# A change to a kernel

A Trainium2 kernel in Tile for eight cores. Each change is traced through the code before it is run; then its result is given, and at the end why.

## The inputs

From the reference program:

~~~python
kernel_name = 'mk_decoder_preln_d1_seqx_r4_1216a4'
~~~

The reference program's inputs, by name, type and shape, before any split over the cores:

~~~text
x: bfloat16 [4, 1024, 256]
ctx_1024: bfloat16 [4, 77, 256]
L0_attn_Wq: bfloat16 [256, 256]
L0_attn_bq: bfloat16 [256]
L0_attn_Wk: bfloat16 [256, 256]
L0_attn_bk: bfloat16 [256]
L0_attn_Wv: bfloat16 [256, 256]
L0_attn_bv: bfloat16 [256]
L0_attn_Wo: bfloat16 [256, 256]
L0_attn_bo: bfloat16 [256]
L0_attn_orf: bfloat16 [64, 16]
L0_xattn_Wq: bfloat16 [256, 256]
L0_xattn_bq: bfloat16 [256]
L0_xattn_Wk: bfloat16 [256, 256]
L0_xattn_bk: bfloat16 [256]
L0_xattn_Wv: bfloat16 [256, 256]
L0_xattn_bv: bfloat16 [256]
L0_xattn_Wo: bfloat16 [256, 256]
L0_xattn_bo: bfloat16 [256]
L0_ffn_gate_w: bfloat16 [16, 256]
L0_ffn_w_gate_up: bfloat16 [16, 256, 256]
L0_ffn_w_down: bfloat16 [16, 128, 256]
L0_ffn_shared_w_gate: bfloat16 [704, 256]
L0_ffn_shared_w_up: bfloat16 [704, 256]
L0_ffn_shared_w_down: bfloat16 [256, 704]
L0_ffn_shared_gate_w: bfloat16 [1, 256]
~~~

## The kernel

This version passes the check below.

~~~python
from contextlib import ExitStack
import concourse.bass as bass
import concourse.tile as tile
from concourse import mybir
from concourse.libnrt import ArmIdentity
from concourse.kernels.custom_comms.operand import get_peer_info
BF = mybir.dt.bfloat16
F32 = mybir.dt.float32
U32 = mybir.dt.uint32
ALU = mybir.AluOpType
ACTF = mybir.ActivationFunctionType
AX = mybir.AxisListType
POOL = mybir.EngineType.Pool
SP = mybir.EngineType.SP
NT = 4
GROUPS = [list(range(8))]
def input_shard_spec():
    return {
        "x": (("core_a", "core_b"), "hbm", None),
        "ctx_1024": (("core_a", "core_b"), None, None),
    }
def kernel(tc, ins, outs):
    nc = tc.nc
    comm = ExitStack()
    consts = tc.sbuf_pool(name="consts", bufs=1)
    work = tc.sbuf_pool(name="work", bufs=2)
    psum = tc.psum_pool(name="psum", bufs=2)
    dram = tc.tile_pool(name="dram", bufs=1, space=bass.MemoryType.DRAM)
    with consts as cp, work as wp, psum as pp, dram as dp, tc.manual_schedule():
        _body(tc, nc, ins, outs[0], comm, cp, wp, pp, dp)
def _body(tc, nc, ins, out, comm, cp, wp, pp, dp):
    def const(shape, dt, name):
        return cp.tile(shape, dt, name=name)
    def mmps(name="mm"):
        return pp.tile([128, 512], F32, name=name, tag="mm", bufs=4)
    def trps(name="tr"):
        return pp.tile([128, 1024], BF, name=name, tag="mm", bufs=4)
    def axps(name="ax"):
        return pp.tile([128, 512], F32, name=name, tag="aux", bufs=2)
    def axtr(name="axt"):
        return pp.tile([128, 1024], BF, name=name, tag="aux", bufs=2)
    resb = [pp.tile([128, 2, 256], F32, name=f"res{k}", tag=f"res{k}", bufs=1) for k in range(2)]
    def res(t):
        return resb[t % 2][:, t // 2, :]
    def mm(o, lhsT, rhs, start, stop=True):
        nc.tensor.matmul(o, lhsT=lhsT, rhs=rhs, start=start, stop=stop, skip_group_check=True)
    x_sb = const([128, NT, 256], BF, "x_sb")
    xin = ins["x"].rearrange("b n d -> (b n) d").rearrange("(t p) d -> p t d", p=128)
    def load_w(name, eng):
        t = const([128, 2, 256], BF, "w_" + name)
        eng.dma_start(t[:], ins[name].rearrange("(c p) i -> p c i", p=128))
        return t
    def load_col(name, eng):
        t = const([128, 2], BF, "c_" + name)
        eng.dma_start(t[:], ins[name].rearrange("(c p) -> p c", p=128))
        return t
    def load_row_b(name, eng):
        t = const([128, 256], BF, "r_" + name)
        eng.dma_start(t[:], ins[name].rearrange("(o n) -> o n", o=1).broadcast_to([128, 256]))
        return t
    nc.sync.dma_start(x_sb[:, 0:2, :], xin[:, 0:2, :])
    nc.scalar.dma_start(x_sb[:, 2:4, :], xin[:, 2:4, :])
    orf_n = const([64, 16], BF, "orf_n")
    nc.scalar.dma_start(orf_n[:], ins["L0_attn_orf"][:, :])
    nc.scalar.preload_act_table_set("natural_log_exp_and_others")
    wk_n = load_w("L0_attn_Wk", nc.sync)
    wv_n = load_w("L0_attn_Wv", nc.sync)
    bk_c = load_col("L0_attn_bk", nc.scalar)
    wq_n = load_w("L0_attn_Wq", nc.sync)
    bq_c = load_col("L0_attn_bq", nc.sync)
    bv_b = load_row_b("L0_attn_bv", nc.sync)
    wo_n = load_w("L0_attn_Wo", nc.sync)
    xwk = load_w("L0_xattn_Wk", nc.sync)
    ctx = const([77, 256], BF, "ctx")
    nc.sync.dma_start(ctx[:], ins["ctx_1024"].rearrange("b n d -> (b n) d"))
    xbk_c = load_col("L0_xattn_bk", nc.sync)
    xbv_c = load_col("L0_xattn_bv", nc.sync)
    xwv = load_w("L0_xattn_Wv", nc.sync)
    xwo = load_w("L0_xattn_Wo", nc.sync)
    xwq = load_w("L0_xattn_Wq", nc.sync)
    bo_b = load_row_b("L0_attn_bo", nc.sync)
    xbq_c = load_col("L0_xattn_bq", nc.sync)
    xbo_b = load_row_b("L0_xattn_bo", nc.sync)
    gw_n = const([17, 256], BF, "gw_n")
    nc.sync.dma_start(gw_n[0:16, :], ins["L0_ffn_gate_w"][:, :])
    nc.sync.dma_start(gw_n[16:17, :], ins["L0_ffn_shared_gate_w"][:, :])
    def load_sh(name):
        t = const([128, 6, 256], BF, "s_" + name)
        src = ins[name]
        nc.sync.dma_start(t[:, 0:5, :], src[0:640, :].rearrange("(c p) i -> p c i", p=128))
        nc.sync.dma_start(t[0:64, 5, :], src[640:704, :])
        return t
    sg_n = load_sh("L0_ffn_shared_w_gate")
    su_n = load_sh("L0_ffn_shared_w_up")
    sd_n = const([128, 2, 704], BF, "sd_n")
    nc.sync.dma_start(sd_n[:], ins["L0_ffn_shared_w_down"].rearrange("(c p) f -> p c f", p=128))
    wgu = []
    wdn = []
    for g in range(4):
        t = const([128, 4, 2, 256], BF, f"wgu{g}")
        nc.sync.dma_start(
            t[:].rearrange("p e k f -> p (e k) f"),
            ins["L0_ffn_w_gate_up"][4 * g : 4 * g + 4].rearrange("e (k p) f -> p (e k) f", p=128),
        )
        wgu.append(t)
        t = const([128, 4, 256], BF, f"wdn{g}")
        nc.sync.dma_start(t[:], ins["L0_ffn_w_down"][4 * g : 4 * g + 4].rearrange("e f d -> f e d"))
        wdn.append(t)
    ones_b = const([128, 512], BF, "ones_b")
    nc.vector.memset(ones_b[:], 1.0)
    ones_f = const([128, 128], F32, "ones_f")
    nc.vector.memset(ones_f[:], 1.0)
    nhalf = const([128, 2], F32, "nhalf")
    nc.vector.memset(nhalf[:], -0.5)
    eps = const([128, 1], F32, "eps")
    nc.vector.memset(eps[:], 1e-5)
    ident = const([128, 128], BF, "ident")
    nc.gpsimd.affine_select(ident[:], ones_b[:, 0:128], pattern=[[-1, 128]], compare_op=ALU.is_equal, fill=0.0, base=0, channel_multiplier=1)
    pidx = const([128, 1], mybir.dt.int32, "pidx")
    nc.gpsimd.iota(pidx[:], pattern=[[0, 1]], base=0, channel_multiplier=1)
    pbit = const([128, 1], mybir.dt.int32, "pbit")
    nc.vector.tensor_scalar(pbit[:], pidx[:], 16, None, op0=ALU.bitwise_and)
    bm = const([128, 2], F32, "bm")
    nc.vector.tensor_scalar(bm[:, 1:2], pbit[:], 0.0625, None, op0=ALU.mult)
    nc.vector.tensor_scalar(bm[:, 0:1], bm[:, 1:2], -1.0, 1.0, op0=ALU.mult, op1=ALU.add)
    idf = const([128, 128], F32, "idf")
    nc.gpsimd.affine_select(idf[:], ones_f[:], pattern=[[-1, 128]], compare_op=ALU.is_equal, fill=0.0, base=0, channel_multiplier=1)
    pm = const([128, 2], F32, "pm")
    nc.gpsimd.affine_select(pm[:, 0:1], ones_f[:, 0:1], pattern=[[0, 1]], compare_op=ALU.is_ge, fill=0.0, base=63, channel_multiplier=-1)
    nc.gpsimd.affine_select(pm[:, 1:2], ones_f[:, 0:1], pattern=[[0, 1]], compare_op=ALU.is_ge, fill=0.0, base=-64, channel_multiplier=1)
    vaug = const([128, NT, 16, 17], BF, "vaug")
    nc.gpsimd.memset(vaug[:].rearrange("p t h d -> p (t h) d")[:, :, 16:17], 1.0)
    iot = const([128, 16], F32, "iot")
    nc.gpsimd.iota(iot[:], pattern=[[1, 16]], base=0, channel_multiplier=0, allow_small_or_imprecise_dtypes=True)
    gbuf = [const([128, 8, 256], BF, f"gbuf{t}") for t in range(NT)]
    def clear(eng, t):
        eng.memset(gbuf[t][:].rearrange("p r d -> p (r d)"), 0.0)
    bkf = const([128, 2], F32, "bkf")
    bqf = const([128, 2], F32, "bqf")
    clear(nc.gpsimd, 0)
    nc.gpsimd.tensor_copy(bkf[:], bk_c[:])
    nc.gpsimd.tensor_copy(bqf[:], bq_c[:])
    clear(nc.gpsimd, 1)
    xbkf = const([128, 2], F32, "xbkf")
    nc.gpsimd.tensor_copy(xbkf[:], xbk_c[:])
    xbvf = const([128, 2], F32, "xbvf")
    nc.gpsimd.tensor_copy(xbvf[:], xbv_c[:])
    clear(nc.gpsimd, 2)
    clear(nc.gpsimd, 3)
    bm_b = bm[:].rearrange("p (h o) -> p h o", o=1).broadcast_to([128, 2, 64])
    nbd = const([128, 2, 64], BF, "nbd")
    nc.vector.tensor_scalar(nbd[:], bm_b, -0.125, None, op0=ALU.mult)
    warm = axps("warm")
    def warm_up(n):
        for k in range(n):
            mm(warm[:], ones_b[:, 0:128], ones_b[:], True)
    def transposes_w(w, alloc):
        ps = alloc()
        for i in range(2):
            for o in range(2):
                nc.tensor.transpose(ps[:, i * 256 + o * 128 : i * 256 + (o + 1) * 128], w[:, o, i * 128 : (i + 1) * 128], ident[:])
        return ps
    def evac(name, shape, ps, fn):
        t = const(shape, BF, name)
        fn(t[:], ps)
        return t
    def evac_w(name, ps, fn):
        t = const([128, 2, 256], BF, name)
        fn(t[:].rearrange("p c o -> p (c o)"), ps[:, 0:512])
        return t
    vcopy, acopy = nc.vector.tensor_copy, nc.scalar.copy
    def ln_stats(srcs):
        n = len(srcs)
        mv = wp.tile([128, n, 2], F32, name="mv", bufs=4)
        sts = [wp.tile([128, 6], F32, name="st", bufs=8) for _ in srcs]
        for k, s in enumerate(srcs):
            nc.vector.bn_stats(sts[k][:], s)
        for k in range(n):
            nc.vector.bn_aggr(mv[:, k, :], sts[k][:])
        return mv
    def ln_rstd_act(mv):
        lv = wp.tile([128, 2], F32, name="lv", bufs=4)
        nc.scalar.activation(lv[:], mv[:, :, 1], ACTF.Ln, bias=eps[:])
        rs = wp.tile([128, 2], F32, name="rs", bufs=4)
        nc.scalar.activation(rs[:], lv[:], ACTF.Exp, scale=-0.5)
        return rs
    def ln_rstd_pow(mv):
        ve = wp.tile([128, 2], F32, name="ve", bufs=4)
        nc.vector.tensor_scalar(ve[:], mv[:, :, 1], 1e-5, None, op0=ALU.add)
        rs = wp.tile([128, 2], F32, name="rs", bufs=4)
        nc.gpsimd.tensor_tensor(rs[:], ve[:], nhalf[:], op=ALU.pow)
        return rs
    def norm_v(dst, src, mv, rs, k):
        nc.vector.tensor_scalar(dst, src, mv[:, k, 0:1], rs[:, k : k + 1], op0=ALU.subtract, op1=ALU.mult)
    xT1 = const([128, 2, 512], BF, "xT1")
    warm_up(7)
    pwk = transposes_w(wk_n, trps)
    mvs = [ln_stats([x_sb[:, 0, :], x_sb[:, 1, :]])]
    rss = [ln_rstd_act(mvs[0])]
    mvs.append(ln_stats([x_sb[:, 2, :], x_sb[:, 3, :]]))
    rss.append(ln_rstd_act(mvs[1]))
    orep = const([64, 8, 16], BF, "orep")
    vcopy(orep[:], orf_n[:].rearrange("m (o d) -> m o d", o=1).broadcast_to([64, 8, 16]))
    wkT = evac_w("wkT", pwk, acopy)
    warm_up(3)
    tp = axtr()
    nc.tensor.transpose(tp[:, 0:64], orep[:].rearrange("m h d -> m (h d)"), ident[0:64, 0:64])
    pwv = transposes_w(wv_n, trps)
    orT = const([128, 64], F32, "orT")
    xps = []
    for g in range(2):
        xn = wp.tile([128, 2, 256], BF, name="xn", bufs=2)
        for k in range(2):
            norm_v(xn[:, k, :], x_sb[:, 2 * g + k, :], mvs[g], rss[g], k)
        ps = trps()
        for tt in range(2):
            for c in range(2):
                nc.tensor.transpose(ps[:, c * 256 + tt * 128 : c * 256 + (tt + 1) * 128], xn[:, tt, c * 128 : (c + 1) * 128], ident[:])
        xps.append(ps)
        if g == 0:
            acopy(xT1[:, :, 0:256], ps[:, 0:512].rearrange("p (c n) -> p c n", c=2))
            wvT = evac_w("wvT", pwv, acopy)
    vcopy(xT1[:, :, 256:512], xps[1][:, 0:512].rearrange("p (c n) -> p c n", c=2))
    nc.vector.tensor_scalar(orT[:], tp[:, 0:64], 0.5, None, op0=ALU.mult)
    obd = const([128, 2, 64], BF, "obd")
    nc.vector.tensor_tensor(obd[:], orT[:].rearrange("p (o m) -> p o m", o=1).broadcast_to([128, 2, 64]), bm_b, op=ALU.mult)
    obd2 = obd[:].rearrange("p h m -> p (h m)")
    nbd2 = nbd[:].rearrange("p h m -> p (h m)")
    kT = const([128, 2, 512], BF, "kT")
    k2T = const([128, 2, 512], BF, "k2T")
    qT = const([128, 2, 512], BF, "qT")
    q2T = const([128, 2, 512], BF, "q2T")
    kp = [mmps(f"kp{c}") for c in range(2)]
    for g in range(2):
        gs = slice(g * 256, (g + 1) * 256)
        for c in range(2):
            for i in range(2):
                mm(kp[c][:, gs], wkT[:, i, c * 128 : (c + 1) * 128], xT1[:, i, gs], g == 0 and i == 0, i == 1)
    nc.scalar.activation(kT[:, 0, :], kp[0][:], ACTF.Identity, bias=bkf[:, 0:1])
    nc.vector.tensor_scalar(kT[:, 1, :], kp[1][:], bkf[:, 1:2], None, op0=ALU.add)
    nc.vector.tensor_tensor(k2T[:, 0, :], kT[:, 0, :], kT[:, 0, :], op=ALU.mult)
    nc.scalar.activation(k2T[:, 1, :], kT[:, 1, :], ACTF.Square)
    vp = [resb[h][:].rearrange("p t d -> p (t d)") for h in range(2)]
    for h in range(2):
        for tt in range(2):
            t = 2 * h + tt
            for i in range(2):
                mm(vp[h][:, tt * 256 : (tt + 1) * 256], xT1[:, i, t * 128 : (t + 1) * 128], wvT[:, i, :], tt == 0 and i == 0, i == 1)
        nc.vector.tensor_tensor(
            vaug[:, 2 * h : 2 * h + 2, :, 0:16], vp[h].rearrange("p (t h d) -> p t h d", t=2, h=16),
            bv_b[:].rearrange("p (o h d) -> p o h d", o=1, h=16).broadcast_to([128, 2, 16, 16]), op=ALU.add,
        )
    kphi = const([128, 2, 4, 4, 128], BF, "kphi")
    kvp = axps("kvp")
    def k_feat(ps, p, rgs, cts):
        for c, tt in cts:
            ts = slice((2 * p + tt) * 128, (2 * p + tt + 1) * 128)
            for k, (a, b) in enumerate(((kT, obd2), (k2T, nbd2))):
                for rg in rgs:
                    rs = slice(32 * rg, 32 * rg + 32)
                    q = (2 * c + tt) * 128
                    mm(ps[rg][:, q : q + 128], a[rs, c, ts], b[rs, :], c == 0 and tt == 0 and k == 0, k == 1)
    def k_exp(ps, p, rg):
        nc.scalar.activation(kphi[:, p, rg, :, :].rearrange("p q m -> p (q m)"), ps[rg][:], ACTF.Exp)
    def kv_sum(p, rg):
        for tt in range(2):
            for c in range(2):
                j = 4 * c + rg
                mm(kvp[:, j * 34 : (j + 1) * 34], kphi[:, p, rg, 2 * c + tt, :],
                   vaug[:, 2 * p + tt, 2 * j : 2 * j + 2, :].rearrange("p h d -> p (h d)"), False, p == 1 and tt == 1)
    eps6 = [const([128, 128], BF, f"eps6{k}") for k in range(2)]
    nc.gpsimd.memset(eps6[0][:], 9.98377799987793e-07)
    nc.gpsimd.memset(eps6[1][:], 1e-06 - 9.98377799987793e-07)
    def kv_eps(k):
        for t in range(NT):
            mm(kvp[:, 0:272], eps6[k][:], vaug[:, t, :, :].rearrange("p h d -> p (h d)"), k == 0 and t == 0, False)
    kv_mine = const([128, 272], BF, "kv_mine")
    def heads(ap, c, hh):
        return ap.rearrange("p (j h d) -> p j h d", j=8, h=2)[:, 4 * c : 4 * c + 4, hh, :]
    def kv_fold(c):
        for hh in range(2):
            nc.vector.tensor_scalar(heads(kv_mine[:], c, hh), heads(kvp[:, 0:272], c, hh), pm[:, hh : hh + 1], None, op0=ALU.mult)
    def q_proj(c):
        qp = resb[c][:].rearrange("p t d -> p (t d)")
        for i in range(2):
            mm(qp, wqT[:, i, c * 128 : (c + 1) * 128], xT1[:, i, :], i == 0, i == 1)
        nc.vector.tensor_scalar(qT[:, c, :], qp, bqf[:, c : c + 1], None, op0=ALU.add)
        nc.vector.tensor_tensor(q2T[:, c, :], qT[:, c, :], qT[:, c, :], op=ALU.mult)
    def transposes_2(wa, wb):
        ps = axtr()
        for k, wn in enumerate((wa, wb)):
            for i in range(2):
                for o in range(2):
                    q = k * 512 + i * 256 + o * 128
                    nc.tensor.transpose(ps[:, q : q + 128], wn[:, o, i * 128 : (i + 1) * 128], ident[:])
        return ps
    def evac_2(name, ps, fn):
        t = const([128, 2, 2, 256], BF, name)
        fn(t[:].rearrange("p k c o -> p (k c o)"), ps[:])
        return t[:, 0], t[:, 1]
    CT = [(0, 0), (0, 1), (1, 0), (1, 1)]
    kps = [mmps(f"kps{rg}") for rg in range(4)]
    k_feat(kps, 0, range(4), CT)
    pwq = axtr()
    for i in range(2):
        for o in range(2):
            nc.tensor.transpose(pwq[:, i * 256 + o * 128 : i * 256 + (o + 1) * 128], wq_n[:, o, i * 128 : (i + 1) * 128], ident[:])
    for c in range(2):
        nc.tensor.transpose(pwq[:, 512 + c * 128 : 512 + c * 128 + 77], ctx[:, c * 128 : (c + 1) * 128], ident[0:77, 0:77])
    wqT = evac_w("wqT", pwq, vcopy)
    ctxT = evac("ctxT", [128, 2, 77], pwq[:, 512:768].rearrange("p (c n) -> p c n", c=2)[:, :, 0:77], vcopy)
    kpt = [None] * 4
    for rg in range(4):
        k_exp(kps, 0, rg)
        kpt[rg] = mmps(f"kpt{rg}")
        k_feat(kpt, 1, [rg], CT)
        if rg in (1, 2):
            q_proj(rg - 1)
    w = {}
    for rg in range(4):
        k_exp(kpt, 1, rg)
    px = transposes_2(wo_n, xwk)
    woT, xwkT = evac_2("wT2", px, vcopy)
    kv_eps(0)
    kv_eps(1)
    for rg in range(4):
        kv_sum(0, rg)
    px = transposes_2(xwv, xwo)
    for rg in range(4):
        kv_sum(1, rg)
    kv_fold(0)
    kv_fold(1)
    xwvT, w["xwoT"] = evac_2("wT3", px, vcopy)
    kv_peer = const([128, 272], BF, "kv_peer")
    cc = comm.enter_context(tc.collective(replica_groups=GROUPS, shared_outs=[kv_peer[:]] + [g[:] for g in gbuf], sems=1 + NT))
    sems = cc.sems
    for arm in tc.SwitchCoreId([POOL], n=128):
        base = arm.logical - arm.logical % 8
        rank = arm.logical % 8
        dst = _arm_of(base + (rank ^ 1))
        info = get_peer_info(arm.pa, dst.pa)
        cc.remote_dma(kv_peer[:], kv_mine[:], remote_sem=sems[NT], pid=info.peer_pid, routing_id=info.peer_routing_id, dma_engine_mask=info.peer_dma_mask)
        cc.wait_inc(sems[NT], info.peer_dma_mask.bit_count(), acquire=[kv_peer[:]])
    qphi = [const([128, 4, 2, 256], BF, f"qphi{g}") for g in range(2)]
    qps = [None, None]
    def q_feat(g):
        gs = slice(g * 256, (g + 1) * 256)
        qps[g] = [mmps(f"qps{rg}") for rg in range(4)]
        for c in range(2):
            for k, (a, b) in enumerate(((qT, obd2), (q2T, nbd2))):
                for rg in range(4):
                    rs = slice(32 * rg, 32 * rg + 32)
                    mm(qps[g][rg][:, c * 256 : (c + 1) * 256], b[rs, :], a[rs, c, gs], c == 0 and k == 0, k == 1)
    def q_exp(g, rg):
        nc.scalar.activation(qphi[g][:, rg, :, :].rearrange("p c n -> p (c n)"), qps[g][rg][:], ACTF.Exp)
    q_feat(0)
    for rg in range(4):
        q_exp(0, rg)
    q_feat(1)
    for rg in range(4):
        q_exp(1, rg)
    def p_split(nm, wT, bias):
        ps = axps()
        hi = const([128, 2, 77], BF, nm + "h")
        lo = const([128, 2, 77], BF, nm + "l")
        for o in range(2):
            for i in range(2):
                mm(ps[:, o * 128 : o * 128 + 77], wT[:, i, o * 128 : (o + 1) * 128], ctxT[:, i, :], o == 0 and i == 0, i == 1)
        f = const([128, 2, 77], F32, nm + "f")
        for o in range(2):
            nc.vector.tensor_scalar(f[:, o, :], ps[:, o * 128 : o * 128 + 77], bias[:, o : o + 1], None, op0=ALU.add)
        nc.gpsimd.tensor_copy(hi[:], f[:])
        nc.gpsimd.tensor_tensor(lo[:], f[:], hi[:], op=ALU.subtract)
        w[nm] = (hi, lo)
    def p_mT():
        ps = axps()
        for o in range(2):
            for k in range(2):
                for c in range(2):
                    mm(ps[:, o * 128 : o * 128 + 77], xwq[:, c, o * 128 : (o + 1) * 128], w["xk"][k][:, c, :], o == 0 and c == 0 and k == 0, c == 1 and k == 1)
        for k in range(2):
            for c in range(2):
                mm(ps[0:1, 256:333], xbq_c[:, c : c + 1], w["xk"][k][:, c, :], False, c == 1 and k == 1)
        w["mT"] = evac("mT", [128, 2, 77], ps[:, 0:256].rearrange("p (c n) -> p c n", c=2)[:, :, 0:77], vcopy)
        w["kb"] = evac("kb", [1, 77], ps[0:1, 256:333], vcopy)
    def p_gT():
        ps = axtr()
        for c in range(2):
            nc.tensor.transpose(ps[:, c * 32 : c * 32 + 17], gw_n[:, c * 128 : (c + 1) * 128], ident[0:17, 0:17])
        w["gT"] = evac("gT", [128, 2, 17], ps[:, 0:64].rearrange("p (c n) -> p c n", c=2)[:, :, 0:17], vcopy)
    p_split("xk", xwkT, xbkf)
    p_split("xv", xwvT, xbvf)
    for t in range(NT):
        mm(res(t), ident[:], x_sb[:, t, :], t < 2, False)
        mm(res(t), ident[:], bo_b[:], False, False)
    def p_sh(wn, dst, i, fn, alloc=axtr):
        ps = alloc()
        for o in range(6):
            m = 128 if o < 5 else 64
            nc.tensor.transpose(ps[:, o * 128 : o * 128 + m], wn[0:m, o, i * 128 : (i + 1) * 128], ident[0:m, 0:m])
        fn(dst[:, i, :], ps[:, 0:704])
    sgT = const([128, 2, 704], BF, "sgT")
    suT = const([128, 2, 704], BF, "suT")
    sdT = const([128, 6, 256], BF, "sdT")
    p_sh(sg_n, sgT, 0, vcopy)
    p_sh(sg_n, sgT, 1, vcopy)
    p_mT()
    p_gT()
    kvt = const([128, 272], BF, "kvt")
    nc.vector.tensor_tensor(kvt[:], kv_mine[:], kv_peer[:], op=ALU.add)
    kve = const([128, 272], BF, "kve")
    nc.vector.tensor_scalar(kve[:], kvt[:], 1e-6, None, op0=ALU.mult)
    st = [{}, {}]
    sig = [const([128, 2], F32, f"sig{g}") for g in range(2)]
    cbb = [const([128, 16, 256], BF, f"cbb{g}") for g in range(2)]
    xT3 = [None, None]
    def tt_s(tt):
        return slice(tt * 128, (tt + 1) * 128)
    def c1(g, alloc):
        s = st[g]
        s["nd"] = []
        for tt in range(2):
            ps = alloc("nd")
            for j in range(8):
                mm(ps[:, j * 34 : (j + 1) * 34], qphi[g][:, j % 4, j // 4, tt_s(tt)], kvt[:, j * 34 : (j + 1) * 34], j == 0, False)
            mm(ps[:, 0:272], ones_b[:, 0:128], kve[:], False, True)
            s["nd"].append(ps)
    def c2(g, tts=(0, 1)):
        s = st[g]
        if 0 in tts:
            s["at"] = wp.tile([128, 2, 16, 16], BF, name="at", bufs=2)
        for tt in tts:
            nd = s["nd"][tt][:, 0:272].rearrange("p (h d) -> p h d", h=16)
            rd = wp.tile([128, 16, 1], F32, name="rd", bufs=2)
            nc.vector.reciprocal(rd[:], nd[:, :, 16:17])
            nc.vector.tensor_tensor(s["at"][:, tt], nd[:, :, 0:16], rd[:].broadcast_to([128, 16, 16]), op=ALU.mult)
    def c3(g):
        s = st[g]
        tp = trps()
        for tt in range(2):
            for c in range(2):
                nc.tensor.transpose(tp[:, c * 256 + tt * 128 : c * 256 + (tt + 1) * 128], s["at"][:, tt].rearrange("p h d -> p (h d)")[:, c * 128 : (c + 1) * 128], ident[:])
        s["atp"] = tp
    def c3e(g, fn):
        s = st[g]
        tp = s["atp"]
        s["atT"] = wp.tile([128, 2, 256], BF, name="atT", bufs=2)
        fn(s["atT"][:].rearrange("p c n -> p (c n)"), tp[:, 0:512])
    def c4(g):
        s = st[g]
        for tt in range(2):
            for c in range(2):
                mm(res(2 * g + tt), s["atT"][:, c, tt_s(tt)], woT[:, c, :], False, c == 1)
    def l1(g):
        st[g]["mv"] = ln_stats([res(2 * g), res(2 * g + 1)])
    def l2(g, pow_):
        st[g]["rs"] = (ln_rstd_pow if pow_ else ln_rstd_act)(st[g]["mv"])
    def l3(g):
        s = st[g]
        nm = wp.tile([128, 1], F32, name="nmr", bufs=4)
        nc.vector.scalar_tensor_tensor(nm[:], s["mv"][:, 1, 0:1], -1.0, s["rs"][:, 1:2], op0=ALU.mult, op1=ALU.mult)
        s["xn"] = wp.tile([128, 2, 256], F32, name="xnf", bufs=2)
        norm_v(s["xn"][:, 0, :], res(2 * g), s["mv"], s["rs"], 0)
        nc.scalar.activation(s["xn"][:, 1, :], res(2 * g + 1), ACTF.Identity, bias=nm[:], scale=s["rs"][:, 1:2])
    def l4(g, name):
        s = st[g]
        ps = mmps()
        for tt in range(2):
            for c in range(2):
                nc.tensor.transpose(ps[:, c * 256 + tt * 128 : c * 256 + (tt + 1) * 128], s["xn"][:, tt, c * 128 : (c + 1) * 128], idf[:])
        s["hi2"] = const([128, 2, 256], BF, f"{name}h{g}")
        s["lo2"] = const([128, 2, 256], BF, f"{name}l{g}")
        s["lnp"] = ps
    def l4e(g, fn):
        s = st[g]
        s["hi"], s["lo"] = s["hi2"], s["lo2"]
        fn(s["hi"][:].rearrange("p c n -> p (c n)"), s["lnp"][:])
    def l5(g):
        s = st[g]
        nc.vector.tensor_tensor(s["lo"][:].rearrange("p c n -> p (c n)"), s["lnp"][:], s["hi"][:].rearrange("p c n -> p (c n)"), op=ALU.subtract)
    def s1(g):
        s = st[g]
        ps = mmps()
        for tt in range(2):
            sc = ps[:, tt * 128 : tt * 128 + 77]
            for i in range(2):
                mm(sc, s["hi"][:, i, tt_s(tt)], w["mT"][:, i, :], tt == 0 and i == 0, False)
            mm(sc, ones_b[0:1, 0:128], w["kb"][:], False, True)
        s["sc"] = ps[:, 0:256].rearrange("p (t n) -> p t n", t=2)[:, :, 0:77]
    def s1m(g):
        s = st[g]
        mx = wp.tile([128, 2], F32, name="mx", bufs=2)
        nc.vector.tensor_reduce(mx[:], s["sc"], axis=AX.X, op=ALU.max)
        s["nm"] = wp.tile([128, 2], F32, name="nm", bufs=2)
        nc.vector.tensor_scalar(s["nm"][:], mx[:], -0.0625, None, op0=ALU.mult)
    def s2(g):
        s = st[g]
        ex = wp.tile([128, 2, 77], F32, name="ex", bufs=2)
        sm = wp.tile([128, 2], F32, name="sm", bufs=2)
        for tt in range(2):
            nc.scalar.activation(ex[:, tt, :], s["sc"][:, tt, :], ACTF.Exp, bias=s["nm"][:, tt : tt + 1], scale=0.0625, accum_out=sm[:, tt : tt + 1])
        s["ex"], s["sm"] = ex, sm
    def s2n(g):
        s = st[g]
        ex, sm = s["ex"], s["sm"]
        rc = wp.tile([128, 2, 1], F32, name="rc", bufs=2)
        nc.vector.reciprocal(rc[:], sm[:].rearrange("p (t o) -> p t o", o=1))
        s["pr"] = wp.tile([128, 2, 77], BF, name="pr", bufs=2)
        nc.vector.tensor_tensor(s["pr"][:], ex[:], rc[:].broadcast_to([128, 2, 77]), op=ALU.mult)
    def s3a(g, ks=("hi", "lo")):
        s = st[g]
        for k in ks:
            for tt in range(2):
                for i in range(2):
                    mm(res(2 * g + tt), s[k][:, i, tt_s(tt)], w["xwoT"][:, i, :], False, False)
    def s3(g):
        s = st[g]
        tp = trps()
        for tt in range(2):
            nc.tensor.transpose(tp[0:77, tt_s(tt)], s["pr"][:, tt, :], ident[:])
        s["pTp"] = tp
    def s3e(g):
        s = st[g]
        tp = s["pTp"]
        s["pT"] = wp.tile([77, 256], BF, name="pT", bufs=2)
        acopy(s["pT"][:], tp[0:77, 0:256])
    def s4(g):
        for tt in range(2):
            mm(res(2 * g + tt), st[g]["pT"][:, tt_s(tt)], w["vwo"][:], False, True)
    def r1(g):
        s = st[g]
        ps = mmps()
        n = 0
        for k in ("hi", "lo"):
            for tt in range(2):
                for i in range(2):
                    mm(ps[:, tt * 32 : tt * 32 + 17], s[k][:, i, tt_s(tt)], w["gT"][:, i, :], n == 0, k == "lo" and i == 1)
                    n += 1
        s["lgp"] = ps
    def r2(g):
        s = st[g]
        lg = wp.tile([128, 2, 17], F32, name="lg", bufs=2)
        vcopy(lg[:], s["lgp"][:, 0:64].rearrange("p (t n) -> p t n", t=2)[:, :, 0:17])
        m8 = wp.tile([128, 2, 8], F32, name="m8", bufs=2)
        i8 = wp.tile([128, 2, 8], U32, name="i8", bufs=2)
        for tt in range(2):
            nc.vector.max(m8[:, tt, :], lg[:, tt, 0:16])
        dz = wp.tile([128, 2, 2], F32, name="dz", bufs=2)
        nc.vector.tensor_tensor(dz[:, 0, :], m8[:, :, 0], m8[:, :, 1], op=ALU.subtract)
        vcopy(dz[:, 1, :], lg[:, :, 16])
        s["th"] = wp.tile([128, 2, 2], F32, name="th", bufs=2)
        nc.scalar.activation(s["th"][:], dz[:], ACTF.Tanh, scale=0.5)
        for tt in range(2):
            nc.vector.max_index(i8[:, tt, :], m8[:, tt, :], lg[:, tt, 0:16])
        s["ixf"] = wp.tile([128, 2, 2], F32, name="ixf", bufs=2)
        vcopy(s["ixf"][:].rearrange("p k t -> p t k"), i8[:, :, 0:2])
    def r3(g):
        s = st[g]
        th = s["th"]
        wg = wp.tile([128, 2, 2], F32, name="wg", bufs=2)
        nc.vector.tensor_scalar(wg[:, 0, :], th[:, 0, :], 0.5, 0.5, op0=ALU.mult, op1=ALU.add)
        nc.vector.tensor_scalar(wg[:, 1, :], th[:, 0, :], -0.5, 0.5, op0=ALU.mult, op1=ALU.add)
        nc.vector.tensor_scalar(sig[g][:], th[:, 1, :], 0.5, 0.5, op0=ALU.mult, op1=ALU.add)
        cmb = wp.tile([128, 2, 2, 16], F32, name="cmb", bufs=2)
        nc.vector.tensor_tensor(
            cmb[:], iot[:].rearrange("p (a b e) -> p a b e", a=1, b=1).broadcast_to([128, 2, 2, 16]),
            s["ixf"][:].rearrange("p k (t o) -> p k t o", o=1).broadcast_to([128, 2, 2, 16]), op=ALU.is_equal,
        )
        nc.vector.tensor_tensor(cmb[:], cmb[:], wg[:].rearrange("p k (t o) -> p k t o", o=1).broadcast_to([128, 2, 2, 16]), op=ALU.mult)
        s["comb"] = wp.tile([128, 2, 16], BF, name="comb", bufs=2)
        nc.vector.tensor_tensor(s["comb"][:], cmb[:, 0], cmb[:, 1], op=ALU.add)
    def r4(g):
        s = st[g]
        tp = trps()
        for tt in range(2):
            nc.tensor.transpose(tp[0:16, tt_s(tt)], s["comb"][:, tt, :], ident[:])
        combT = wp.tile([16, 256], BF, name="combT", bufs=2)
        vcopy(combT[:], tp[0:16, 0:256])
        comb_d = dp.tile([16, 256], BF, name=f"comb_d{g}")
        nc.sync.dma_start(comb_d[:], combT[:])
        for q in range(2):
            nc.sync.dma_start(
                cbb[g][:, 8 * q : 8 * q + 8, :].rearrange("p e n -> p (e n)"),
                comb_d[8 * q : 8 * q + 8, :].rearrange("(o e) n -> o (e n)", o=1).broadcast_to([128, 2048]),
            )
    def p_vwo():
        ps = axps()
        for k in range(2):
            for c in range(2):
                mm(ps[0:77, 0:256], w["xv"][k][:, c, :], w["xwoT"][:, c, :], c == 0 and k == 0, False)
        mm(ps[0:77, 0:256], ident[0:77, 0:77], xbo_b[0:77, :], False, True)
        w["vwp"] = ps
    def p_vwo_e(fn):
        w["vwo"] = evac("vwo", [77, 256], w["vwp"][0:77, 0:256], fn)
    def p_sd(h, fn):
        ps = axtr()
        for jj in range(3):
            j = 3 * h + jj
            m = 128 if j < 5 else 64
            for c in range(2):
                nc.tensor.transpose(ps[0:m, jj * 256 + c * 128 : jj * 256 + (c + 1) * 128], sd_n[:, c, j * 128 : j * 128 + m], ident[:])
        if h == 0:
            fn(sdT[:, 0:3, :].rearrange("p j d -> p (j d)"), ps[:, 0:768])
        else:
            fn(sdT[:, 3:5, :].rearrange("p j d -> p (j d)"), ps[:, 0:512])
            fn(sdT[0:64, 5, :], ps[0:64, 512:768])
    c1(0, axps)
    p_sh(su_n, suT, 0, acopy, trps)
    p_sh(su_n, suT, 1, acopy, trps)
    c2(0)
    c3(0)
    c3e(0, acopy)
    c1(1, mmps)
    c4(0)
    c2(1)
    c3(1)
    l1(0)
    l2(0, False)
    c3e(1, vcopy)
    p_vwo()
    c4(1)
    l3(0)
    p_vwo_e(acopy)
    l4(0, "xT2")
    l4e(0, acopy)
    l1(1)
    s1(0)
    l5(0)
    s1m(0)
    l2(1, False)
    s3a(0, ("hi", "lo"))
    s2(0)
    l3(1)
    s2n(0)
    s3(0)
    s3e(0)
    l4(1, "xT2")
    s4(0)
    l4e(1, acopy)
    s1(1)
    l1(0)
    l2(0, True)
    p_sd(0, acopy)
    p_sd(1, acopy)
    s1m(1)
    l5(1)
    s2(1)
    l3(0)
    nc.scalar.preload_act_table_set("silu_and_others")
    l4(0, "xT3")
    l4e(0, vcopy)
    xT3[0] = st[0]["hi"]
    pend = []
    def ffn_up(g, lg_w, lu_w, m, comb_ap, down):
        pg = mmps("pg")
        for i in range(2):
            mm(pg[0:m, 0:256], lg_w(i), xT3[g][:, i, :], i == 0, i == 1)
        for i in range(2):
            mm(pg[0:m, 256:512], lu_w(i), xT3[g][:, i, :], False, i == 1)
        sg = wp.tile([128, 256], BF, name="sg", bufs=4)
        nc.scalar.activation(sg[0:m, :], pg[0:m, 0:256], ACTF.Silu)
        if comb_ap is not None:
            sc = wp.tile([128, 256], BF, name="sc", bufs=4)
            nc.vector.tensor_tensor(sc[0:m, :], sg[0:m, :], comb_ap, op=ALU.mult)
        else:
            sc = sg
        hT = wp.tile([128, 256], BF, name="hT", bufs=4)
        nc.vector.tensor_tensor(hT[0:m, :], pg[0:m, 256:512], sc[0:m, :], op=ALU.mult)
        pend.append((hT, m, down))
        if len(pend) > 2:
            ffn_down()
    def ffn_down():
        hT, m, down = pend.pop(0)
        down(hT, m)
    sacc = [None, None]
    def shared(g, j):
        m = 128 if j < 5 else 64
        if j == 0:
            sacc[g] = axps(f"sacc{g}")
        def down(hT, m):
            for tt in range(2):
                mm(sacc[g][:, tt * 256 : (tt + 1) * 256], hT[0:m, tt_s(tt)], sdT[0:m, j, :], j == 0 and tt == 0, j == 5)
        ffn_up(g, lambda i: sgT[:, i, j * 128 : j * 128 + m], lambda i: suT[:, i, j * 128 : j * 128 + m], m, None, down)
    def expert(g, e):
        q, r = divmod(e, 4)
        def down(hT, m):
            for tt in range(2):
                mm(res(2 * g + tt), hT[:, tt_s(tt)], wdn[q][:, r, :], False, e == 15)
        ffn_up(g, lambda i: wgu[q][:, r, i, 0:128], lambda i: wgu[q][:, r, i, 128:256], 128, cbb[g][:, e, :], down)
    yo = [const([128, 256], BF, f"yo{t}") for t in range(NT)]
    outv = out.rearrange("b n d -> (b n) d").rearrange("(r t p) d -> p r t d", r=8, t=NT)
    ssc = [const([128, 256], F32, f"ssc{t}") for t in range(NT)]
    def shared_scale(g):
        for tt in range(2):
            nc.scalar.mul(ssc[2 * g + tt][:], sacc[g][:, tt * 256 : (tt + 1) * 256], sig[g][:, tt : tt + 1])
    def finish(g):
        for t in (2 * g, 2 * g + 1):
            nc.vector.tensor_tensor(yo[t][:], res(t), ssc[t][:], op=ALU.add)
        for arm in tc.SwitchCoreId([POOL], n=128):
            base = arm.logical - arm.logical % 8
            rank = arm.logical % 8
            if rank != 0:
                dst = _arm_of(base)
                info = get_peer_info(arm.pa, dst.pa)
                for t in (2 * g, 2 * g + 1):
                    cc.remote_dma(gbuf[t][:, rank, :], yo[t][:], remote_sem=sems[t], pid=info.peer_pid, routing_id=info.peer_routing_id, dma_engine_mask=info.peer_dma_mask)
            else:
                for t in (2 * g, 2 * g + 1):
                    n = 0
                    for r in range(1, 8):
                        src = _arm_of(base + r)
                        n += get_peer_info(src.pa, arm.pa).peer_dma_mask.bit_count()
                    cc.wait_inc(sems[t], n, acquire=[gbuf[t][:]])
        if g == 1:
            comm.close()
        for t in (2 * g, 2 * g + 1):
            nc.scalar.dma_start(outv[:, 0, t, :], yo[t][:])
        for t in (2 * g, 2 * g + 1):
            nc.sync.dma_start(outv[:, 1:8, t, :], gbuf[t][:, 1:8, :])
    shared(0, 0)
    s2n(1)
    shared(0, 1)
    l5(0)
    s3(1)
    s3e(1)
    s3a(1)
    r1(0)
    shared(0, 2)
    s4(1)
    r2(0)
    l1(1)
    l2(1, True)
    shared(0, 3)
    r3(0)
    l3(1)
    r4(0)
    shared(0, 4)
    l4(1, "xT3")
    l4e(1, acopy)
    xT3[1] = st[1]["hi"]
    l5(1)
    shared(0, 5)
    r1(1)
    shared(1, 0)
    r2(1)
    r3(1)
    shared(1, 1)
    r4(1)
    for j in range(2, 6):
        shared(1, j)
    for e in range(16):
        expert(0, e)
        if e == 2:
            shared_scale(0)
    expert(1, 0)
    expert(1, 1)
    shared_scale(1)
    finish(0)
    for e in range(2, 16):
        expert(1, e)
    ffn_down()
    ffn_down()
    finish(1)
_ARMS = {}
def _arm_of(logical):
    if not _ARMS:
        for k in range(128):
            a = ArmIdentity(k, n=128)
            _ARMS[a.logical] = a
    return _ARMS[logical]
~~~

## The check

Each version is built for the chip and then run in the instruction-level simulator with its race detector on. The run must end, and the outputs must be finite and agree with the reference within bounds. A version can fail by a data race, a semaphore race, a deadlock, NaN or inf, wrong values, a read of memory that it has not written, or a refusal by the build. The simulator fills memory that was never written with NaN and refuses most reads of bytes that still belong to an earlier tile. Tile gives a tile its slot at its first write; tiles of one tag take their slots in the order in which the code first writes them, while other ready work may be reordered; a deadlock over slots is found when the kernel is built.

## Change 1, to the kernel above

~~~diff
--- before.py
+++ after.py
@@ -206,6 +206,7 @@
     tp = axtr()
     nc.tensor.transpose(tp[:, 0:64], orep[:].rearrange("m h d -> m (h d)"), ident[0:64, 0:64])
     pwv = transposes_w(wv_n, trps)
+    pwq = transposes_w(wq_n, axtr)
     orT = const([128, 64], F32, "orT")
     xps = []
     for g in range(2):
@@ -221,6 +222,7 @@
             acopy(xT1[:, :, 0:256], ps[:, 0:512].rearrange("p (c n) -> p c n", c=2))
             wvT = evac_w("wvT", pwv, acopy)
     vcopy(xT1[:, :, 256:512], xps[1][:, 0:512].rearrange("p (c n) -> p c n", c=2))
+    wqT = evac_w("wqT", pwq, vcopy)
     nc.vector.tensor_scalar(orT[:], tp[:, 0:64], 0.5, None, op0=ALU.mult)
     obd = const([128, 2, 64], BF, "obd")
     nc.vector.tensor_tensor(obd[:], orT[:].rearrange("p (o m) -> p o m", o=1).broadcast_to([128, 2, 64]), bm_b, op=ALU.mult)
@@ -246,10 +248,19 @@
             t = 2 * h + tt
             for i in range(2):
                 mm(vp[h][:, tt * 256 : (tt + 1) * 256], xT1[:, i, t * 128 : (t + 1) * 128], wvT[:, i, :], tt == 0 and i == 0, i == 1)
+    qp = [axps(f"qp{c}") for c in range(2)]
+    for c in range(2):
+        for i in range(2):
+            mm(qp[c][:], wqT[:, i, c * 128 : (c + 1) * 128], xT1[:, i, :], i == 0, i == 1)
+    for c in range(2):
+        nc.vector.tensor_scalar(qT[:, c, :], qp[c][:], bqf[:, c : c + 1], None, op0=ALU.add)
+    for h in range(2):
         nc.vector.tensor_tensor(
             vaug[:, 2 * h : 2 * h + 2, :, 0:16], vp[h].rearrange("p (t h d) -> p t h d", t=2, h=16),
             bv_b[:].rearrange("p (o h d) -> p o h d", o=1, h=16).broadcast_to([128, 2, 16, 16]), op=ALU.add,
         )
+    for c in range(2):
+        nc.vector.tensor_tensor(q2T[:, c, :], qT[:, c, :], qT[:, c, :], op=ALU.mult)
     kphi = const([128, 2, 4, 4, 128], BF, "kphi")
     kvp = axps("kvp")
     def k_feat(ps, p, rgs, cts):
@@ -267,25 +278,23 @@
             for c in range(2):
                 j = 4 * c + rg
                 mm(kvp[:, j * 34 : (j + 1) * 34], kphi[:, p, rg, 2 * c + tt, :],
-                   vaug[:, 2 * p + tt, 2 * j : 2 * j + 2, :].rearrange("p h d -> p (h d)"), False, p == 1 and tt == 1)
-    eps6 = [const([128, 128], BF, f"eps6{k}") for k in range(2)]
-    nc.gpsimd.memset(eps6[0][:], 9.98377799987793e-07)
-    nc.gpsimd.memset(eps6[1][:], 1e-06 - 9.98377799987793e-07)
-    def kv_eps(k):
+                   vaug[:, 2 * p + tt, 2 * j : 2 * j + 2, :].rearrange("p h d -> p (h d)"), p == 0 and rg == 0 and tt == 0 and c == 0, p == 1 and tt == 1)
+    vsm = const([128, 272], F32, "vsm")
+    def kv_eps():
+        vsp = resb[0][:].rearrange("p t d -> p (t d)")
         for t in range(NT):
-            mm(kvp[:, 0:272], eps6[k][:], vaug[:, t, :, :].rearrange("p h d -> p (h d)"), k == 0 and t == 0, False)
+            mm(vsp[:, 0:272], ones_b[:, 0:128], vaug[:, t, :, :].rearrange("p h d -> p (h d)"), t == 0, t == NT - 1)
+        for hh in range(2):
+            nc.vector.tensor_scalar(
+                vsm[:].rearrange("p (j h d) -> p j h d", j=8, h=2)[:, :, hh, :], vsp[:, 0:272].rearrange("p (j h d) -> p j h d", j=8, h=2)[:, :, hh, :],
+                1e-6, pm[:, hh : hh + 1], op0=ALU.mult, op1=ALU.mult,
+            )
     kv_mine = const([128, 272], BF, "kv_mine")
-    def heads(ap, c, hh):
-        return ap.rearrange("p (j h d) -> p j h d", j=8, h=2)[:, 4 * c : 4 * c + 4, hh, :]
-    def kv_fold(c):
+    def heads(ap, hh):
+        return ap.rearrange("p (j h d) -> p j h d", j=8, h=2)[:, :, hh, :]
+    def kv_fold():
         for hh in range(2):
-            nc.vector.tensor_scalar(heads(kv_mine[:], c, hh), heads(kvp[:, 0:272], c, hh), pm[:, hh : hh + 1], None, op0=ALU.mult)
-    def q_proj(c):
-        qp = resb[c][:].rearrange("p t d -> p (t d)")
-        for i in range(2):
-            mm(qp, wqT[:, i, c * 128 : (c + 1) * 128], xT1[:, i, :], i == 0, i == 1)
-        nc.vector.tensor_scalar(qT[:, c, :], qp, bqf[:, c : c + 1], None, op0=ALU.add)
-        nc.vector.tensor_tensor(q2T[:, c, :], qT[:, c, :], qT[:, c, :], op=ALU.mult)
+            nc.vector.scalar_tensor_tensor(heads(kv_mine[:], hh), heads(kvp[:, 0:272], hh), pm[:, hh : hh + 1], heads(vsm[:], hh), op0=ALU.mult, op1=ALU.add)
     def transposes_2(wa, wb):
         ps = axtr()
         for k, wn in enumerate((wa, wb)):
@@ -298,38 +307,51 @@
         t = const([128, 2, 2, 256], BF, name)
         fn(t[:].rearrange("p k c o -> p (k c o)"), ps[:])
         return t[:, 0], t[:, 1]
+    qphi = [const([128, 4, 2, 256], BF, f"qphi{g}") for g in range(2)]
+    qps = [[None] * 4, [None] * 4]
+    def q_feat(g, rgs):
+        gs = slice(g * 256, (g + 1) * 256)
+        for rg in rgs:
+            qps[g][rg] = mmps(f"qps{rg}")
+        for c in range(2):
+            for k, (a, b) in enumerate(((qT, obd2), (q2T, nbd2))):
+                for rg in rgs:
+                    rs = slice(32 * rg, 32 * rg + 32)
+                    mm(qps[g][rg][:, c * 256 : (c + 1) * 256], b[rs, :], a[rs, c, gs], c == 0 and k == 0, k == 1)
+    def q_exp(g, rg):
+        nc.scalar.activation(qphi[g][:, rg, :, :].rearrange("p c n -> p (c n)"), qps[g][rg][:], ACTF.Exp)
     CT = [(0, 0), (0, 1), (1, 0), (1, 1)]
     kps = [mmps(f"kps{rg}") for rg in range(4)]
     k_feat(kps, 0, range(4), CT)
-    pwq = axtr()
-    for i in range(2):
-        for o in range(2):
-            nc.tensor.transpose(pwq[:, i * 256 + o * 128 : i * 256 + (o + 1) * 128], wq_n[:, o, i * 128 : (i + 1) * 128], ident[:])
-    for c in range(2):
-        nc.tensor.transpose(pwq[:, 512 + c * 128 : 512 + c * 128 + 77], ctx[:, c * 128 : (c + 1) * 128], ident[0:77, 0:77])
-    wqT = evac_w("wqT", pwq, vcopy)
-    ctxT = evac("ctxT", [128, 2, 77], pwq[:, 512:768].rearrange("p (c n) -> p c n", c=2)[:, :, 0:77], vcopy)
-    kpt = [None] * 4
+    kpt = [mmps(f"kpt{rg}") for rg in range(4)]
+    w = {}
     for rg in range(4):
         k_exp(kps, 0, rg)
-        kpt[rg] = mmps(f"kpt{rg}")
-        k_feat(kpt, 1, [rg], CT)
-        if rg in (1, 2):
-            q_proj(rg - 1)
-    w = {}
+    k_feat(kpt, 1, (0, 1), CT)
+    k_exp(kpt, 1, 0)
+    k_exp(kpt, 1, 1)
+    kv_eps()
+    k_feat(kpt, 1, (2, 3), CT)
+    k_exp(kpt, 1, 2)
+    k_exp(kpt, 1, 3)
     for rg in range(4):
-        k_exp(kpt, 1, rg)
+        kv_sum(0, rg)
+    q_feat(0, (0, 1))
+    q_exp(0, 0)
+    q_exp(0, 1)
     px = transposes_2(wo_n, xwk)
     woT, xwkT = evac_2("wT2", px, vcopy)
-    kv_eps(0)
-    kv_eps(1)
-    for rg in range(4):
-        kv_sum(0, rg)
-    px = transposes_2(xwv, xwo)
     for rg in range(4):
         kv_sum(1, rg)
-    kv_fold(0)
-    kv_fold(1)
+    kv_fold()
+    q_feat(0, (2, 3))
+    q_exp(0, 2)
+    q_exp(0, 3)
+    psc = axtr()
+    for c in range(2):
+        nc.tensor.transpose(psc[:, c * 128 : c * 128 + 77], ctx[:, c * 128 : (c + 1) * 128], ident[0:77, 0:77])
+    ctxT = evac("ctxT", [128, 2, 77], psc[:, 0:256].rearrange("p (c n) -> p c n", c=2)[:, :, 0:77], vcopy)
+    px = transposes_2(xwv, xwo)
     xwvT, w["xwoT"] = evac_2("wT3", px, vcopy)
     kv_peer = const([128, 272], BF, "kv_peer")
     cc = comm.enter_context(tc.collective(replica_groups=GROUPS, shared_outs=[kv_peer[:]] + [g[:] for g in gbuf], sems=1 + NT))
@@ -341,24 +363,12 @@
         info = get_peer_info(arm.pa, dst.pa)
         cc.remote_dma(kv_peer[:], kv_mine[:], remote_sem=sems[NT], pid=info.peer_pid, routing_id=info.peer_routing_id, dma_engine_mask=info.peer_dma_mask)
         cc.wait_inc(sems[NT], info.peer_dma_mask.bit_count(), acquire=[kv_peer[:]])
-    qphi = [const([128, 4, 2, 256], BF, f"qphi{g}") for g in range(2)]
-    qps = [None, None]
-    def q_feat(g):
-        gs = slice(g * 256, (g + 1) * 256)
-        qps[g] = [mmps(f"qps{rg}") for rg in range(4)]
-        for c in range(2):
-            for k, (a, b) in enumerate(((qT, obd2), (q2T, nbd2))):
-                for rg in range(4):
-                    rs = slice(32 * rg, 32 * rg + 32)
-                    mm(qps[g][rg][:, c * 256 : (c + 1) * 256], b[rs, :], a[rs, c, gs], c == 0 and k == 0, k == 1)
-    def q_exp(g, rg):
-        nc.scalar.activation(qphi[g][:, rg, :, :].rearrange("p c n -> p (c n)"), qps[g][rg][:], ACTF.Exp)
-    q_feat(0)
-    for rg in range(4):
-        q_exp(0, rg)
-    q_feat(1)
-    for rg in range(4):
-        q_exp(1, rg)
+    q_feat(1, (0, 1))
+    q_exp(1, 0)
+    q_exp(1, 1)
+    q_feat(1, (2, 3))
+    q_exp(1, 2)
+    q_exp(1, 3)
     def p_split(nm, wT, bias):
         ps = axps()
         hi = const([128, 2, 77], BF, nm + "h")
@@ -569,8 +579,14 @@
         nc.vector.tensor_tensor(cmb[:], cmb[:], wg[:].rearrange("p k (t o) -> p k t o", o=1).broadcast_to([128, 2, 2, 16]), op=ALU.mult)
         s["comb"] = wp.tile([128, 2, 16], BF, name="comb", bufs=2)
         nc.vector.tensor_tensor(s["comb"][:], cmb[:, 0], cmb[:, 1], op=ALU.add)
-    def r4(g):
-        s = st[g]
+    def r4(g, n_pe):
+        s = st[g]
+        for e in range(0, n_pe, 2):
+            ps = axps("cb")
+            for k in range(2):
+                for tt in range(2):
+                    mm(ps[:, k * 256 + tt * 128 : k * 256 + (tt + 1) * 128], s["comb"][:, tt, e + k : e + k + 1].broadcast_to([128, 128]), ident[:], k == 0 and tt == 0, True)
+            acopy(cbb[g][:, e : e + 2, :].rearrange("p e n -> p (e n)"), ps[:])
         tp = trps()
         for tt in range(2):
             nc.tensor.transpose(tp[0:16, tt_s(tt)], s["comb"][:, tt, :], ident[:])
@@ -578,10 +594,11 @@
         vcopy(combT[:], tp[0:16, 0:256])
         comb_d = dp.tile([16, 256], BF, name=f"comb_d{g}")
         nc.sync.dma_start(comb_d[:], combT[:])
-        for q in range(2):
+        h = n_pe + (16 - n_pe) // 2
+        for a, b in ((n_pe, h), (h, 16)):
             nc.sync.dma_start(
-                cbb[g][:, 8 * q : 8 * q + 8, :].rearrange("p e n -> p (e n)"),
-                comb_d[8 * q : 8 * q + 8, :].rearrange("(o e) n -> o (e n)", o=1).broadcast_to([128, 2048]),
+                cbb[g][:, a:b, :].rearrange("p e n -> p (e n)"),
+                comb_d[a:b, :].rearrange("(o e) n -> o (e n)", o=1).broadcast_to([128, (b - a) * 256]),
             )
     def p_vwo():
         ps = axps()
@@ -606,50 +623,48 @@
             fn(sdT[0:64, 5, :], ps[0:64, 512:768])
     c1(0, axps)
     p_sh(su_n, suT, 0, acopy, trps)
-    p_sh(su_n, suT, 1, acopy, trps)
     c2(0)
     c3(0)
     c3e(0, acopy)
+    p_sh(su_n, suT, 1, acopy, trps)
     c1(1, mmps)
     c4(0)
     c2(1)
     c3(1)
     l1(0)
     l2(0, False)
+    l3(0)
     c3e(1, vcopy)
     p_vwo()
-    c4(1)
-    l3(0)
-    p_vwo_e(acopy)
     l4(0, "xT2")
     l4e(0, acopy)
-    l1(1)
+    p_vwo_e(acopy)
+    c4(1)
     s1(0)
     l5(0)
     s1m(0)
-    l2(1, False)
     s3a(0, ("hi", "lo"))
     s2(0)
-    l3(1)
+    l1(1)
+    l2(1, False)
     s2n(0)
     s3(0)
     s3e(0)
-    l4(1, "xT2")
     s4(0)
-    l4e(1, acopy)
-    s1(1)
     l1(0)
     l2(0, True)
-    p_sd(0, acopy)
-    p_sd(1, acopy)
+    l3(1)
+    l4(1, "xT2")
+    l4e(1, acopy)
+    p_sd(0, vcopy)
+    s1(1)
+    l3(0)
     s1m(1)
-    l5(1)
     s2(1)
-    l3(0)
-    nc.scalar.preload_act_table_set("silu_and_others")
     l4(0, "xT3")
     l4e(0, vcopy)
     xT3[0] = st[0]["hi"]
+    nc.scalar.preload_act_table_set("silu_and_others")
     pend = []
     def ffn_up(g, lg_w, lu_w, m, comb_ap, down):
         pg = mmps("pg")
@@ -718,46 +733,42 @@
         for t in (2 * g, 2 * g + 1):
             nc.sync.dma_start(outv[:, 1:8, t, :], gbuf[t][:, 1:8, :])
     shared(0, 0)
+    p_sd(1, vcopy)
     s2n(1)
+    l5(1)
     shared(0, 1)
     l5(0)
     s3(1)
     s3e(1)
+    shared(0, 2)
+    r1(0)
+    r2(0)
     s3a(1)
-    r1(0)
-    shared(0, 2)
+    shared(0, 3)
     s4(1)
-    r2(0)
-    l1(1)
-    l2(1, True)
-    shared(0, 3)
     r3(0)
-    l3(1)
-    r4(0)
     shared(0, 4)
-    l4(1, "xT3")
-    l4e(1, acopy)
-    xT3[1] = st[1]["hi"]
-    l5(1)
     shared(0, 5)
-    r1(1)
-    shared(1, 0)
-    r2(1)
-    r3(1)
-    shared(1, 1)
-    r4(1)
-    for j in range(2, 6):
-        shared(1, j)
+    r4(0, 6)
+    steps = {
+        0: lambda: (l1(1), l2(1, True)), 2: lambda: l3(1), 4: lambda: (l4(1, "xT3"), l4e(1, acopy)), 5: lambda: l5(1),
+        6: lambda: r1(1), 7: lambda: r2(1), 8: lambda: r3(1), 10: lambda: r4(1, 0),
+    }
     for e in range(16):
         expert(0, e)
+        if e in steps:
+            steps[e]()
+    xT3[1] = st[1]["hi"]
+    for j in range(6):
+        shared(1, j)
+        if j == 1:
+            shared_scale(0)
+        if j == 2:
+            finish(0)
+    for e in range(16):
+        expert(1, e)
         if e == 2:
-            shared_scale(0)
-    expert(1, 0)
-    expert(1, 1)
-    shared_scale(1)
-    finish(0)
-    for e in range(2, 16):
-        expert(1, e)
+            shared_scale(1)
     ffn_down()
     ffn_down()
     finish(1)
~~~

### Trace

1. Hunks in order.
 - Wq transposes move early into an `aux` bank, with `wqT` evacuated by VectorE.
 - Q projection leaves `resb` for two `aux` tiles `qp0`, `qp1`; the `vaug` adds get their own loop.
 - `kv_sum` gains a start flag. `eps6` goes; `kv_eps` writes `resb[0]` and `vsm`. `kv_fold` becomes one `scalar_tensor_tensor` per `hh`.
 - `q_feat` is split by row groups and moved before the exchange. ctx transposes move to `psc`.
 - `r4(g, n_pe)` builds `n_pe` rows on TensorE through `axps("cb")`; DMAs cover the rest.
 - The middle sequence is reordered. Group 1's norm and router steps now run inside the group 0 expert loop. `finish(0)` moves to `shared(1, 2)`.

2. Early `aux` slots (2). `warm` takes A and `tp` takes B. `pwq` needs A, whose last user is `warm_up(3)`, earlier on TensorE. `qp0` needs one slot and `qp1` the other. They are freed by `wqT = evac_w(...)` and by the `orT` scale, both VectorE operations before any VectorE read of `qp`. No wait points forward. `kvp` is created after `qp` but first written in `kv_sum(0, 0)`, by which time both `qT` operations are issued.

3. Is `wqT` or `xT1` read before it is written? `wqT` is evacuated before the kp matmuls, and `xT1[:, :, 256:512]` just before it. `qp[c]` is 512 fp32 columns, one bank, started at `i == 0` and ended at `i == 1`. `bqf` comes from a Pool copy in the prologue. All have writers.

4. `kvp` flags. The removed `kv_eps` opened this bank, so the new start must come first there. Call `kv_sum(0, 0)`, trip `tt=0, c=0`, j=0: start true, clearing the bank bits. Trip `c=1`, j=4, columns 136:170: no start, bit clear, overwrite. Trip `tt=1, c=0`: j=0, bit set, add. A middle call, rg=2, first touches j=2 and j=6 and overwrites. The last, `kv_sum(1, 3)`, `tt=1, c=1`, j=7, columns 238:272, adds. Eight j blocks each receive four terms, with no second start. The Trainium skill's PSUM page allows this idiom: one `first_mm` per bank, disjoint columns.

5. Is the eps term still the same number? The old one was 1e-6 times the token sum of `vaug`, masked by `pm`. Now `vsp` sums four tiles through `ones_b` (t=0 starts, t=3 stops), `vsm` is that times 1e-6 times `pm`, and the fold gives `kvp * pm + vsm`. These are equal. The fold reads one PSUM tensor (`kvp`) and one SBUF tensor (`vsm`), both from partition 0, so neither the single-PSUM-input limit nor the quadrant rule is touched. `vsm` is covered by `hh` 0 and 1 over all eight j.

6. `resb[0]` reuse. `vp[0]` is read by the `vaug` add, and `kv_eps` reads `vaug`, so its start follows that data. Its 272 columns are read into `vsm` before the residual start at `t < 2`. For t=2, `res(2)` is the second half of bank 0, whose bits the t=0 start cleared; it overwrites. This holds.

7. `mm` slots (4) through the features. kps fills four. kpt 0,1 wait for `k_exp(kps, 0, 0)` and `(0, 1)`, already issued on ScalarE; kpt 2,3 likewise. `q_feat(0, (0, 1))` takes slots released by `k_exp(kpt, 1, 0/1)`. `q_feat(0, (2, 3))` uses those of kpt 2,3. Every release is issued earlier. Each row group has its own bank, so row tiles do not share one.

8. `kvp` and `px` together use both `aux` slots. `px` is evacuated before `kv_sum(1, ..)`, and `psc` comes after `kv_fold()`. `ctxT` is written before `p_split` reads it. The odd 77-column transposes may zero column 77 of each 128 block, and the copy reads only 0:77.

9. Middle sequence state. Both uses of `s3a(0)` data hold: `l5(0)` for xT2 precedes it. For group 1, `l4e(1)` binds hi and lo, `l5(1)` runs after `shared(0, 0)`, `s3a(1)` reads afterwards, and the rebinding to xT3 is only at e=4. The second `l3(0)` follows `s4(0)`, `l1(0)`, `l2(0, True)`. `l3(1)` uses `st[1]`, filled after `c4(1)`.

10. Could the late `l5` calls exhaust `mm`? At `shared(0, 0)` the held tiles are the xT2 product of group 1, the scores of group 1 and the xT3 product of group 0. `s2(1)` is already issued to release the scores. `pg` takes the fourth. Its release, the `hT` multiply, needs only its own matmuls and Silu. Then `l5(1)` frees one before `shared(0, 1)`, and `l5(0)` another. At most four are live.

11. `sdT`. `p_sd(1, vcopy)` fills j 3..5 after `shared(0, 0)`; the first down with j=3 is popped in `shared(0, 5)`. `sacc[0]` is first written in `shared(0, 2)`, when the third pending entry pops j=0, after `p_sd(1)`.

12. `r4(0, 6)` under a live `sacc[0]`. The two remaining downs (j=4, 5) pop only in experts 0 and 1, so one `aux` slot stays held. `cb` for e=0 takes the other; e=2 and e=4 must reuse it. A strict rotation would ask for the `sacc[0]` slot, but slots come from the free pool, and `acopy(cbb...)` releases the used one each trip. `sacc[1]` takes it later.

13. `cb` values. The stationary operand is `comb[:, tt, e+k]` with step 0 to 128 columns, and the moving one is `ident`, so every row m, column n gets comb[n]. Columns 0, 128, 256, 384 cover the bank, with one start at the first. The rows copied are e, e+1 for e = 0, 2, 4: rows 0..5. The DMAs take h=11: 6:11 and 11:16, 1280 elements each. For n_pe=0, h=8: 0:8 and 8:16. All 16 rows are written.

14. Expert loop steps. e=0: `l1(1)` reads `res(2)`, `res(3)` after `s4(1)`; expert downs for group 0 write the other halves of those banks, and the tracker orders same-bank access across engines. e=2 `l3`, e=4 `l4`, e=5 `l5`, e=6 `r1`, e=7 `r2`, e=8 `r3`, e=10 `r4`: each input precedes its use. `xT3[1]` is set before `shared(1, 0)`.

15. Ends. After expert 15 two entries are pending; `shared(1, 0)` pops e14 and `shared(1, 1)` pops e15. `shared_scale(0)` at j=1 finds `sacc[0]` complete, and `finish(0)` at j=2 finds `res(0)`, `res(1)` complete. `expert(1, 1)` pops shared j=5, and `shared_scale(1)` follows at e=2. No later Pool work sits behind the receive wait except `finish(1)`.

16. Tables: Exp in `s2(1)` precedes the silu preload; later ScalarE uses are Identity, Copy, Silu and Tanh, as before the change. The added `vsm` is 1088 bytes and removed `eps6` 512, which is small.

17. Weighing: no fault followed from any step. The riskiest new access is the three `cb` tiles beside live `sacc[0]`; it is closed by `acopy(cbb[g][:, e : e + 2, :]...)`, which frees the slot each trip. The remaining doubt is the builder's view of the step-0 stationary operand and of mixed immediate and pointer scalars. The forecast is a pass.

Verdict before the run: it passes the check (chance of passing: 86 in 100).

### Result

The version passed the check.

## Why change 1 passed

A near version read memory that it had not written, or went out of bounds:

~~~text
concourse.bass_interp.WorkerFailure: Worker process crashed during simulation: 1 (exit code 1), 2 (exit code 1), 3 (exit code 1), 4 (exit code 1), 5 (exit code 1), 6 (exit code 1), 7 (exit code 1), 8 (exit code 1)
Worker 1 raised RuntimeError: Attempt to read data for psum tensor kpt2_383 (id: 21) accessed memory that's potentially conflicting with
- kps2_347 (line 35, id: 17)
(The other workers' errors are in this exception's `raised`, and on stderr.)
~~~

From that version to this one:

~~~diff
--- before.py
+++ after.py
@@ -329,8 +329,10 @@
         k_exp(kps, 0, rg)
     k_feat(kpt, 1, (0, 1), CT)
-    for rg in range(4):
-        k_exp(kpt, 1, rg)
+    k_exp(kpt, 1, 0)
+    k_exp(kpt, 1, 1)
     kv_eps()
     k_feat(kpt, 1, (2, 3), CT)
+    k_exp(kpt, 1, 2)
+    k_exp(kpt, 1, 3)
     for rg in range(4):
         kv_sum(0, rg)
~~~

The weak place is the split of the second K feature pass. `kpt = [mmps(f"kpt{rg}") for rg in range(4)]` only names four tiles; each gets its `mm` slot at its first write, inside `k_feat`. The near version issued `k_feat(kpt, 1, (0, 1), CT)` and then `k_exp(kpt, 1, rg)` for all four rg. So `k_exp(kpt, 1, 2)` read `kpt2` before `k_feat(kpt, 1, (2, 3), CT)` had written it. Its message says so: a read for `kpt2_383` met memory potentially conflicting with `kps2_347`, the earlier tile with the same tag.

This version puts `k_exp(kpt, 1, 2)` and `k_exp(kpt, 1, 3)` after `k_feat(kpt, 1, (2, 3), CT)`, so every exponential reads a tile that has a slot and data. The rule that most reads may not meet bytes of an earlier tile comes from the stated check and the message; the missing write comes from the code.

The other risk is `kvp` without its eps opener. The flag `p == 0 and rg == 0 and tt == 0 and c == 0` starts the bank once. By the PSUM page of the Trainium skill, the remaining j blocks then find their bits clear, overwrite at first and add afterwards. The eps term is kept through `vsm`, added in `kv_fold`.

On a chip. No chip run of this version is shown, and a pass in the simulator leaves that open.

The trace in hindsight. The forecast was right. Step 7 treated the decisive buffers, but only as slots: it showed that the kps reads release them in time, and did not set each `k_exp(kpt, 1, rg)` against the `k_feat` that writes its tile. That order is what the near version broke. Steps 4 to 6 close the `kvp`, `vsm` and `resb[0]` risks.

Step 1 is too wide in saying that `q_feat` moved before the exchange: its definition and the `q_feat(0, ..)` calls moved, while both `q_feat(1, ..)` calls still follow the exchange.

Step 15 is false in "sits behind the receive wait": `cc.wait_inc` by default executes nothing and holds no engine, so no Pool work can sit behind it; later accesses of `gbuf[t]` wait for the count.

The pass settles, for build and simulator, both doubts of step 17: the step-0 stationary operand and the immediate beside a pointer scalar. Step 12 rested on slots coming from a free pool; the pass shows no slot deadlock.

To carry over. When a loop of produce and consume calls is split by tile index, check for each index that the call writing the tile is issued before the one reading it, since the `tile()` call gives neither slot nor data.
